# A change to a kernel

A Trainium2 kernel in raw Bass. Each change is traced through the code before it is run; then its result is given, and at the end why.

## The inputs

From the reference program:

~~~python
kernel_name = 'mk_gnn_preln_d1_gnn_r8_7c8c53'
_drawn_inputs = setup_inputs
def setup_inputs(seed: int=0):
    np.random.seed(seed)
    _w = jnp.asarray
    def _rec_inputs():
        import jax
        import jax.numpy as jnp
        _gk = jax.random.key(seed)
        x = -0.0005121 + 1.001 * jax.random.normal(jax.random.fold_in(_gk, 1), (6250, 64), jnp.float32)
        src = jax.random.randint(jax.random.fold_in(_gk, 2), (200000,), 0, 6250, jnp.int32)
        dst = jnp.minimum((6250 * jax.random.uniform(jax.random.fold_in(_gk, 3), (200000,)) ** 2.0).astype(jnp.int32), 49999)
        _o = jnp.argsort(dst, stable=True)
        src = src[_o]
        dst = dst[_o]
        edge_attr_64 = 0.000189758 + 1.00013 * jax.random.normal(jax.random.fold_in(_gk, 12), (200000, 64), jnp.float32)
        return (x, src, dst, edge_attr_64)
    x, src, dst, edge_attr_64 = _rec_inputs()
    def _L0_gnn_setup():
        import jax, jax.numpy as jnp
        import numpy as np
        N_NODES = 6250
        N_EDGES = 100000
        D_NODE = 64
        HID = 64
        N_TGT = 64
        def _init_linear(key, fan_in, fan_out):
            kw, kb = jax.random.split(key)
            bound = 1.0 / np.sqrt(fan_in)
            W = jax.random.uniform(kw, (fan_in, fan_out), minval=-bound, maxval=bound, dtype=jnp.float32)
            b = jax.random.uniform(kb, (fan_out,), minval=-bound, maxval=bound, dtype=jnp.float32)
            return (W, b)
        key = jax.random.key(seed)
        ks = jax.random.split(key, 8)
        x = jax.random.normal(ks[0], (N_NODES, D_NODE), dtype=jnp.float32)
        edge_index = jax.random.randint(ks[1], (2, N_EDGES), 0, N_NODES, dtype=jnp.int64)
        edge_attr = jax.random.normal(ks[2], (N_EDGES, HID), dtype=jnp.float32)
        u = jax.random.normal(ks[3], (1, 16), dtype=jnp.float32)
        batch = jnp.zeros((N_NODES,), dtype=jnp.int64)
        W1a, b1a = _init_linear(ks[4], D_NODE + HID, HID)
        W1b, b1b = _init_linear(ks[5], HID, HID)
        W2a, b2a = _init_linear(ks[6], D_NODE + HID, HID)
        W2b, b2b = _init_linear(ks[7], HID, N_TGT)
        return {'x': x, 'edge_index': edge_index, 'edge_attr': edge_attr, 'u': u, 'batch': batch, 'W1a': W1a, 'b1a': b1a, 'W1b': W1b, 'b1b': b1b, 'W2a': W2a, 'b2a': b2a, 'W2b': W2b, 'b2b': b2b}
    _L0_gnn_all = _L0_gnn_setup()
    _L0_gnn_in = {k: v for k, v in _L0_gnn_all.items() if k in ('u', 'W1a', 'b1a', 'W1b', 'b1b', 'W2a', 'b2a', 'W2b', 'b2b')}
    del _L0_gnn_all
    return {'x': x, 'src': src, 'dst': dst, 'edge_attr_64': edge_attr_64, 'L0_gnn_u': _L0_gnn_in['u'], 'L0_gnn_W1a': _L0_gnn_in['W1a'], 'L0_gnn_b1a': _L0_gnn_in['b1a'], 'L0_gnn_W1b': _L0_gnn_in['W1b'], 'L0_gnn_b1b': _L0_gnn_in['b1b'], 'L0_gnn_W2a': _L0_gnn_in['W2a'], 'L0_gnn_b2a': _L0_gnn_in['b2a'], 'L0_gnn_W2b': _L0_gnn_in['W2b'], 'L0_gnn_b2b': _L0_gnn_in['b2b']}
def setup_inputs(seed=0):
    import zlib
    import numpy as np
    out = dict(_drawn_inputs(seed))
    spreads = {}
    factors = {'edge_attr_64': 8.0,
     'L0_gnn_W1a': 6.748,
     'L0_gnn_b1a': 8.0,
     'L0_gnn_W1b': 2.915,
     'L0_gnn_b1b': 5.064,
     'L0_gnn_b2a': 5.473}
    for name, (base, spread) in spreads.items():
        noise = np.random.default_rng([zlib.crc32(name.encode()), seed]).standard_normal(out[name].shape)
        drawn = base * np.exp(spread * noise) if base else spread * noise
        out[name] = jnp.asarray(drawn.astype(out[name].dtype))
    for name, factor in factors.items():
        out[name] = (out[name] * factor).astype(out[name].dtype)
    return out
~~~

## The kernel

This version passes the check below. Parts that the changes do not touch are left out, as marked.

~~~python
import concourse.bass as bass
from concourse import mybir
from contextlib import ExitStack
N_NODES, D, N_EDGES = 6250, 64, 200000
P = 128
TPG = 6
SUB = 3
SIDES = TPG // SUB
PAIRS_G = TPG // 2
NPG = 4
GE = P * TPG
GROUPS = -(-N_EDGES // GE)
# ... lines 13 to 17 left out
BUCKETS = 10
UNITS = 5
PLACES = P // SIDES
BLOCKS = BUCKETS // SIDES
MACRO = 5
PER = BUCKETS // MACRO
NT = BUCKETS * UNITS
REAL = NT * P
NTURNS = -(-NT // NPG)
NTP = NTURNS * NPG
ROWS = REAL + P
TRASH = REAL
LOCAL = UNITS * P
W = D + 1
R = W + 1
BW = UNITS * W
# ... lines 34 to 41 stand in the diff
CONSTS = 14
POWER_STEP = 1 << 23
FIRST_POWER = (127 + 60) * POWER_STEP
SHIFT = 1.5 * 2.0 ** 23
MACROS = 28
DENSE = MACROS * MACRO
# ... lines 48 to 51 left out
BODY = tuple((t + 1) * EVEN // (DENSE - MACRO) - t * EVEN // (DENSE - MACRO) for t in range(DENSE - MACRO))
DG = DENSE + 1
DT = DG * TPG
FILLS = (((0, 0), (0, 1)), ((0, 2), (0, 3)), ((1, 0), (0, 4)), ((1, 1), (1, 2)), ((1, 3), (1, 4)))
CNT, DIG = D, W
MID = D + 4
LOW = MID + D
RW = LOW + D
PARTS = (0, MID, LOW)
# ... lines 61 to 75 left out
def done(n):
    return n + START
# ... lines 78 to 81 left out
class Count:
    def __init__(self, base, per=0, turn=None):
        self.base, self.per, self.turn = base, per, turn
    def plus(self, k):
        return Count(self.base + k, self.per, self.turn)
    def times(self, k, more=0):
        return self.base * k + more if self.turn is None else self.turn * (self.per * k) + (self.base * k + more)
    def value(self, more=0):
        return self.times(1, more)
    def mod(self, n):
        assert self.per % n == 0
        return self.base % n
# ... lines 94 to 101 left out
def gnn_kernel(nc, x, e_t, src_col, dst_col, src_row, dst_row, weights, row_biases, out):
    f32, i32, i16, bf16 = mybir.dt.float32, mybir.dt.int32, mybir.dt.int16, mybir.dt.bfloat16
# ... lines 104 to 106 left out
    with ExitStack() as ctx:
        def sb(name, shape, dt=f32):
            return ctx.enter_context(nc.sbuf_tensor(name, shape, dt))
# ... lines 110 to 113 left out
        def sems(names):
            return [sem(name) for name in names.split()]
# ... lines 116 to 120 left out
        power_i = sb("power_i", [P, 1], i32)
# ... lines 122 to 126 left out
        minus_b = sb("minus_b", [P, P], bf16)
# ... lines 128 to 165 left out
        at = n_masks + NTP * 3 * D // 2
        bucket = words(at, DT)
        iota_i = words(at + DT, LOCAL).bitcast(i32)
        earlier = at_st[:, 0, 0:P]
# ... lines 170 to 174 left out
        dsti = stage[:, 0:COLS].bitcast(i32)
        dsame = stage[:, COLS:COLS + TPG * RW].rearrange("p (t c) -> p t c", t=TPG)
# ... lines 177 to 181 left out
        base_i = sb("base_i", [P, ALL * SIDES], i32)
        wlane_i = sb("wlane_i", [P, 1], i32)
        wlane = sb("wlane", [P, 1])
        glow = sb("glow", [ROWP, 2, ROWG])
        glow_i = sb("glow_i", [ROWP, ROWG], i32)
        wide = sb("wide", [ROWP, ROWG])
        wides = sb("wides", [ROWP, 1])
        overs = sb("overs", [P, 1])
        fits = sb("fits", [P, 1])
        fits_i = sb("fits_i", [P, 1], i32)
        ids_i = src_t[:].bitcast(i32)
        et = [sb("et_s", [P, SR, GE // 2]), sb("et_d", [P, DR, GE // 2])]
        hots = [sb("hots_s", [P, 2, GE], bf16), sb("hots_d", [P, 2, GE], bf16)]
# ... lines 195 to 204 stand in the diff
        dsidx = sb("dsidx", [P, TPG], i32)
        z_ps = [pb(f"z_ps{b}", [P, 512]) for b in range(2)]
        c_ps = [pb(f"c_ps{b}", [P, 512]) for b in range(2)]
        l1_ps = [pb(f"l1_ps{b}", [P, 512]) for b in range(2)]
        l2_ps = [pb(f"l2_ps{b}", [P, 512]) for b in range(2)]
# ... lines 210 to 217 stand in the diff
        w_in, rowb_in, src_in, dst_in, dsrc_in, base_in = sems("w_in rowb_in src_in dst_in dsrc_in base_in")
        ids_out, bases_out, ptab_out, res_out = sems("ids_out bases_out ptab_out res_out")
        et_in, wp_in, ids_in = ([[sem(f"{n}_{k}{s}") for s in range(r)] for k, r in zip("sd", RING)] for n in ("et", "wp", "ids"))
        gathered = sems("gathered0 gathered1 gathered2")
        scattered = [sem(f"scattered{k}") for k in range(TABLES)]
# ... lines 223 to 232 left out
        hot_ready, z_ready, split_ready, zsum_ready = (sems(f"{n}_s {n}_d") for n in ("hot", "z", "split", "zsum"))
        same_ready, comb_ready, rows_ready, pick_ready, sidx_ready, groups_ended, parts_ready = sems(
            "same_ready comb_ready rows_ready pick_ready sidx_ready groups_ended parts_ready")
# ... lines 236 to 244 left out
        READS = (1, 3)
        def number(kind, g):
            return g.plus(0 if kind == DN else DENSE)
        def pipelined(eng, stages, straight=False):
            far = max(lead for lead, _ in stages)
            def step(b, t, peeled=False):
                for lead, stage in stages:
                    if not peeled or 0 <= t + lead < NTURNS:
                        stage((b + lead) % 2, t + lead)
# ... lines 254 to 263 left out
        with nc.Block() as block:
            @block.sync
            def _(sp):
# ... lines 267 to 280 left out
                sp.dma_start(base_i[:], bases.to_broadcast([P, ALL * SIDES])).then_inc(base_in, 16)
                def load_edges(kind, g):
                    slot = g.mod(RING[kind])
                    sp.dma_start(et[kind][:, slot, :], e_t[:, bass.ds(number(kind, g).times(GE // 2), GE // 2)]
                                 ).then_inc(et_in[kind][slot], 16)
                def load_ids(kind, g):
                    slot = g.mod(RING[kind])
                    src, dst = (ids[a:a + 1, bass.ds(number(kind, g).times(GE), GE)].to_broadcast([P, GE]) for a in range(2))
                    if kind == S:
                        sp.dma_start(ids_s[:, slot, 0, :], src).then_inc(ids_in[S][slot], 16)
                        sp.dma_start(ids_s[:, slot, 1, :], dst).then_inc(ids_in[S][slot], 16)
                    else:
                        sp.dma_start(ids_d[:, slot, :], dst).then_inc(ids_in[DN][slot], 16)
# ... lines 294 to 297 left out
                def load_windows(kind, g, bases_of):
                    slot = g.mod(RING[kind])
                    for side, base in enumerate(bases_of):
                        sp.dma_start(wp[kind][0:3 * WIN, slot, side, :], pieces[bass.ds(base, 3 * WIN), :]).then_inc(wp_in[kind][slot], 16)
# ... lines 302 to 312 left out
                for r, at in enumerate((1, 0)):
                    sp.wait_ge(row_ready[r], 1)
                    sp.dma_start(ids[at:at + 1, :].rearrange("a (p c) -> (a p) c", p=ROWP), row_16[r]).then_inc(ids_out, 16)
# ... lines 316 to 324 left out
                def refill(kind, g):
                    nxt = g.plus(RING[kind])
                    if kind == S:
                        sp.wait_ge(same_ready, done(g.value(1)))
                        sp.sem_inc(sp_past, 1)
                    sp.wait_ge(z_ready[kind], done(g.times(READS[kind], 1)))
# ... lines 331 to 349 left out
                sp.wait_ge(summed, done(PER * DENSE))
# ... lines 351 to 373 left out
            def _(pool):
                nc.gpsimd.memset(ident[:], 0.0).then_inc(consts_ready, 1)
                nc.gpsimd.iota(power_i[:], pattern=[[0, 1]], base=FIRST_POWER, channel_multiplier=-POWER_STEP).then_inc(consts_ready, 1)
                nc.gpsimd.iota(trash_i[:], pattern=[[0, 1]], base=TRASH, channel_multiplier=1).then_inc(consts_ready, 1)
                nc.gpsimd.iota(wlane_i[:], pattern=[[0, 1]], base=0, channel_multiplier=1).then_inc(consts_ready, 1)
                nc.gpsimd.iota(iota_i, pattern=[[1, LOCAL]], base=1, channel_multiplier=0).then_inc(consts_ready, 1)
# ... lines 380 to 383 left out
                nc.gpsimd.tensor_scalar(limit[:], power_i[:].bitcast(f32), 2.5, None, ALU.mult).then_inc(consts_ready, 1)
                nc.gpsimd.tensor_copy(trash[:], trash_i[:]).then_inc(consts_ready, 1)
                nc.gpsimd.tensor_scalar(wlane[:], wlane_i[:], 1.0 / 3, -1.0 / 3, ALU.mult, ALU.add).then_inc(consts_ready, 1)
# ... lines 387 to 389 left out
                nc.gpsimd.tensor_scalar(wlane[:], wlane[:], SHIFT, SHIFT, ALU.add, ALU.subtract).then_inc(consts_ready, 1)
# ... lines 391 to 393 left out
                def zero(k):
                    pool.dma_start(sums[k].rearrange("(p t) w -> p (t w)", p=P), dense[:, 0:ROWS * W // P]).then_inc(scattered[k], 16)
                nc.gpsimd.memset(dense[:], 0.0).then_inc(zeros_ready, 1)
                for kind in (S, DN):
# ... lines 398 to 404 left out
                def rest(b, m):
                    pool.wait_ge(high_ready, done(m + 1))
                    turn = xc[:, bass.ds(m * NPG, NPG), :]
                    nc.gpsimd.tensor_tensor(turn, turn, of_turn(m, 0), ALU.subtract).then_inc(rest_ready, 1)
                def low(b, m):
                    pool.wait_ge(mid_ready, done(m + 1))
                    nc.gpsimd.tensor_tensor(of_turn(m, 2), xc[:, bass.ds(m * NPG, NPG), :], of_turn(m, 1), ALU.subtract).then_inc(low_ready, 1)
# ... lines 412 to 414 left out
                    zero(k)
                pool.wait_ge(consts_ready, CONSTS)
                def scatter_rows(k, t, index, rows):
                    nc.gpsimd.indirect_dma_start(
                        out=sums[t][:, :], out_offset=bass.IndirectOffsetOnAxis(ap=index, axis=0),
# ... lines 420 to 426 stand in the diff
                        tile = Count(g.base * TPG + k, g.per * TPG, g.turn)
                        t, before = tile.mod(TABLES), tile.div(TABLES)
                        pool.wait_ge(scattered[t], before.times(16, 16))
                        pool.sem_inc(pool_past, 1)
                        scatter_rows(k, t, sidx[:, slot, k:k + 1], vv[:, slot, k, 0:W])
                    pool.sem_inc(groups_ended, 1)
                def gather(slot):
                    for k in range(TPG):
                        nc.gpsimd.indirect_dma_start(
                            out=grow[:, slot, k, :, :].rearrange("p c d -> p (c d)"), out_offset=None, in_=p_table[:, :],
                            in_offset=bass.IndirectOffsetOnAxis(ap=gidx[:, slot, k:k + 1], axis=0),
                        ).then_inc(gathered[slot], 16)
                pool.sem_inc(groups_ended, START - LAG)
# ... lines 440 to 442 left out
                with pool.If(fit == 1):
                    def cycle(s, n, t, routes, sums_too):
                        for k in range(n):
                            scatter(s.plus(k))
# ... lines 447 to 449 left out
                with pool.Else():
# ... lines 451 to 453 left out
                    def fetch(kind, g):
                        pool.wait_ge(gidx_ready[kind], done(g.value(1)))
                        pool.sem_inc(pool_past, 1)
                        gather(2 if kind == DN else g.mod(2))
                        if kind == DN:
                            pool.wait_ge(slots_ready, done(g.value()))
                            pool.dma_start(dsrc, ids[0:1, bass.ds(g.times(GE), GE)].to_broadcast([P, GE])).then_inc(dsrc_in, 16)
# ... lines 461 to 467 left out
                    def cycle(s, n, t, routes, sums_too):
                        ended = Count(s.base + min(t.base, DENSE), s.per + t.per, t.turn)
                        for k in range(1, n + 1):
                            if s.per or s.base + k < SPARSE:
                                fetch(S, s.plus(k))
                        if routes:
# ... lines 474 to 480 stand in the diff
                            pool.sem_inc(groups_ended, 1)
                        if routes:
                            pool.wait_ge(dsidx_ready, done(t.value(1)))
                            scatter_any(ended.plus(n), dsidx[:], lambda k: dsame[:, k, 0:W])
                            for at in range(TABLES):
                                pool.wait_ge(scattered[at], ended.plus(n + 1).times(16 * (TPG // TABLES), 16))
                            pool.sem_inc(dense_ended, 1)
                    fetch(S, Count(0))
                    fetch(DN, Count(0))
# ... lines 490 to 496 left out
                b2b = rowb[:, 1:2, :].to_broadcast([P, NTP, D])
                nc.gpsimd.tensor_tensor(xs[:], xs[:], b2b, ALU.add).then_inc(xb_ready, 1)
                pool.wait_ge(summed, done(PER * DENSE))
                for k in range(TABLES):
                    nc.gpsimd.memset(tab[k][:, NT * W:NTP * W], 0.0).then_inc(xb_ready, 1)
                pool.wait_ge(xb_ready, 1 + TABLES)
                pool.sem_inc(pool_sum, START)
                with pool.Fori(0, NTURNS) as m:
                    part = bass.ds(m * (NPG * W), NPG * W)
                    pool.wait_ge(tables_in, done(m + 1))
                    nc.gpsimd.tensor_tensor(tab[1][:, part], tab[1][:, part], tab[2][:, part], ALU.add).then_inc(pool_sum, 1)
            @block.scalar
            def _(act):
# ... lines 510 to 525 left out
                def h_keep(b, m):
                    act.wait_ge(ht_raw, done(m + 1))
                    nc.scalar.activation(ht[:, bass.ds(m * HALF, HALF)], t_ps[b][:, 0:HALF], ACT.Relu).then_inc(ht_kept, 1)
# ... lines 529 to 542 left out
                nc.scalar.activation(minus_b[:], ident[:], ACT.Copy, scale=-1.0).then_inc(ident_b_ready, 1)
                nc.scalar.activation(ident_b[:], ident[:], ACT.Copy).then_inc(ident_b_ready, 1)
                act.wait_ge(wc_raw, 1)
                nc.scalar.activation(wcq[:], c_ps[0][:, 0:P + 1], ACT.Copy).then_inc(wc_ready, 1)
                def main(fit):
                    def split(kind, g, r):
                        if r == 0 and not fit:
                            act.wait_ge(zsum_ready[kind], done(g.times(3, 3)))
# ... lines 551 to 561 stand in the diff
                        act.wait_ge(routing, done(t.times(len(FILLS), f + 1)))
                        bank = l1_ps[f % 2][:, 0:2 * RW].rearrange("p (i c) -> p i c", c=RW)
                        if fit:
                            for half in range(SIDES):
                                first, second = (bucket_at(side, block, half) for side, block in FILLS[f])
                                on = slice(half * PLACES, (half + 1) * PLACES)
                                ins = nc.scalar.activation(
                                    routed[on, t.div(MACRO).mod(2), first:second + 1:second - first, t.mod(MACRO), :], bank[on, :, :], ACT.Copy)
                            ins.then_inc(routed_ready, 1)
                            return
                        tiles = [side * SUB + block for side, block in FILLS[f] if block < SUB]
                        if f == 0:
                            act.wait_ge(dense_ended, done(t.value()))
                        if not tiles:
                            act.wait_ge(routed_ready, done(t.times(len(FILLS), f)))
# ... lines 577 to 580 left out
                        act.wait_ge(u_raw, done(i + 1))
                        nc.scalar.activation(ht[:, bass.ds(i * HALF, HALF)], l2_ps[i % 2][:, 0:HALF], ACT.Identity,
                                             bias=wts[:, C_B2A:C_B2A + 1]).then_inc(u_ready, 1)
                    def cycle(s, n, t, routes, sums_too):
                        if n:
                            keep_rows(s)
# ... lines 587 to 596 stand in the diff
                    split(S, Count(0), 0)
                    for r in range(3):
                        split(DN, Count(0), r)
                    cycles(cycle)
                act.wait_ge(flag_ready, 1)
                fit = act.value_load(fits_i[0:1, 0:1], min_val=0, max_val=1)
# ... lines 603 to 610 left out
                def hidden(b, m):
                    act.wait_ge(hsum_ready, done(m + 1))
                    nc.scalar.activation(hid_st[:, b, :], hid_st[:, b, :], ACT.Relu).then_inc(hid_ready, 1)
                def met_rows(b, m):
                    act.wait_ge(added, done(m + 1))
                    act.wait_ge(met_raw, done(m - 1))
                    count = total[:, bass.ds(m * NPG, NPG), D:W].to_broadcast([P, NPG, D])
# ... lines 618 to 620 left out
            def _(dve):
                steps = [0]
                def step(ins):
                    steps[0] += 1
                    ins.then_inc(dve_step, 1)
                    dve.wait_ge(dve_step, steps[0])
# ... lines 627 to 633 left out
                for kind in (S, DN):
                    nc.vector.memset(r3[kind][:, :, W:MID], 0.0).then_inc(ones_ready, 1)
                    nc.vector.memset(r3[kind][:, :, CNT:W], 1.0).then_inc(ones_ready, 1)
                dve.wait_ge(consts_ready, CONSTS)
                power = power_i[:].bitcast(f32).rearrange("p (a b) -> p a b", a=1).to_broadcast([P, TPG, 1])
                dve.wait_ge(ones_ready, 7)
                nc.vector.tensor_copy(r3[S][:, :, W:R], power).then_inc(ones_ready, 1)
# ... lines 641 to 648 left out
                def row_sum(b, m):
# ... lines 650 to 652 left out
                    nc.vector.tensor_reduce(of(m, 0), xs[:, bass.ds(m * NPG, NPG), :], AX.X, ALU.add).then_inc(sum_ready, 1)
                def centre(b, m):
                    dve.wait_ge(sum_ready, done(m + 1))
                    nc.vector.scalar_tensor_tensor(out=xc[:, bass.ds(m * NPG, NPG), :], in0=on_rows(m, 0), scalar=-1.0 / D,
                                                   in1=xs[:, bass.ds(m * NPG, NPG), :], op0=ALU.mult,
                                                   op1=ALU.add).then_inc(xc_ready, 1)
                def square_sum(b, m):
                    dve.wait_ge(sq_ready, done(m + 1))
                    nc.vector.tensor_reduce(of(m, 1), sq[b].rearrange("p (t d) -> p t d", d=D), AX.X, ALU.add).then_inc(var_ready, 1)
# ... lines 662 to 669 left out
                def p_keep(b, m):
                    dve.wait_ge(p_raw, done(m + 1))
                    nc.vector.tensor_tensor(xc[:, bass.ds(m * NPG, NPG), :],
                                            z_ps[b][:, 0:NPG * D].rearrange("p (t d) -> p t d", d=D),
                                            rowb[:, 0:1, :].to_broadcast([P, NPG, D]), ALU.add).then_inc(p_ready, 1)
# ... lines 675 to 679 left out
                nc.vector.tensor_reduce(wides[:], wide[:], AX.X, ALU.add).then_inc(wides_ready, 1)
# ... lines 681 to 695 left out
                side = [slice(k * SUB * DG, (k + 1) * SUB * DG) for k in range(SIDES)]
# ... lines 697 to 700 left out
                nc.vector.tensor_scalar(place[:, side[0]], bucket[:, side[0]], float(PLACES), 1.0, ALU.mult, ALU.add)
                step(nc.vector.tensor_scalar(place[:, side[1]], place[:, side[1]], float(PLACES), float(PLACES + 1), ALU.mult, ALU.add))
                for b in range(BUCKETS):
# ... lines 704 to 706 left out
                    for k, bank in enumerate((l2_ps[b % 2], l1_ps[b % 2])):
                        chosen = masks[:, b, k * SUB:(k + 1) * SUB, :].rearrange("p k g -> p (k g)").bitcast(mybir.dt.uint16)
                        ins = nc.vector.copy_predicated(pos[:, side[k]], chosen, bank[:, 0:SUB * DG])
                    ins.then_inc(ranks_kept, 1)
                dve.wait_ge(ranks_kept, BUCKETS)
                step(nc.vector.tensor_reduce(overs[:], pos, AX.X, ALU.max))
                step(nc.vector.tensor_scalar(overs[:], overs[:], PLACES - 0.5, None, ALU.is_gt))
                dve.sem_inc(wides_ready, 1)
                step(nc.vector.tensor_tensor(pos, pos, place, ALU.add))
                dve.wait_ge(base_in, 16)
                step(nc.vector.tensor_scalar(basew[:], base_i[:], 1.0 / 3, None, ALU.mult))
                step(nc.vector.tensor_scalar(basew[:], basew[:], SHIFT, SHIFT, ALU.add, ALU.subtract))
                step(nc.vector.tensor_scalar(basew[:], basew[:], wlane[:, 0:1], None, ALU.add))
                dve.wait_ge(fits_raw, 1)
                step(nc.vector.tensor_scalar(fits[:], c_ps[1][:, 0:1], 0.0, None, ALU.is_equal))
                nc.vector.tensor_copy(fits_i[:], fits[:]).then_inc(flag_ready, 1)
                nc.vector.scalar_tensor_tensor(out=digits[:, :, :, 0], in0=by_tile(bucket), scalar=-float(UNITS), in1=by_tile(column),
                                               op0=ALU.mult, op1=ALU.add)
                step(nc.vector.tensor_scalar(digits[:, :, :, 1], by_tile(lane), 1.0, None, ALU.add))
                dve.wait_ge(flag_ready, 1)
                dve.wait_ge(src_ready, 2)
# ... lines 728 to 733 stand in the diff
                        ins = nc.vector.tensor_scalar(hots[kind][:, g.mod(2), half], dst[:, half],
                                                      basew[:, bass.ds(number(kind, g).times(SIDES, k), 1)], None, ALU.is_equal)
                    ins.then_inc(hot_ready[kind], 1)
                def same_src(g):
                    dve.wait_ge(comb_ready, done(g.value(-1)))
                    for k in range(TPG):
                        ins = nc.vector.tensor_scalar(same[:, g.mod(2), k, :], ids_s[:, g.mod(SR), 0, k * P:(k + 1) * P],
                                                      srcf[:, bass.ds(number(S, g).times(TPG, k), 1)], None, ALU.is_equal)
                    ins.then_inc(same_ready, 1)
                def split_rows(g):
                    dve.wait_ge(split_ready[S], done(g.value(1)))
                    for r in range(2):
                        at = PARTS[r]
# ... lines 747 to 765 stand in the diff
                    ins.then_inc(slots_ready, 1)
                def locals_of(n):
                    macro, k = n.div(MACRO), n.mod(MACRO)
                    dve.wait_ge(routed_ready, done(macro.times(len(FILLS) * MACRO, len(FILLS) * MACRO)))
                    rows = routed[:, macro.mod(2), PER * k:PER * (k + 1), :, :]
                    nc.vector.scalar_tensor_tensor(out=local[:, n.mod(2), :].rearrange("p (b g) -> p b g", b=PER), in0=rows[:, :, :, DIG],
                                                   scalar=float(P), in1=rows[:, :, :, DIG + 1],
                                                   op0=ALU.mult, op1=ALU.add).then_inc(local_ready, 1)
                def nodes(n, h):
                    dve.wait_ge(local_ready, done(n.value(1)))
                    for g in range(h * MACRO, (h + 1) * MACRO):
                        nc.vector.tensor_scalar(oh2[:, g, :], iota[:], local[:, n.mod(2), g:g + 1], None,
                                                ALU.is_equal).then_inc(nodes_ready, 1)
                def add_sums(n, h):
                    first = (PER * n.mod(MACRO) + h) * BW
                    dve.wait_ge(summing, done(n.times(BUCKETS, MACRO * (h + 1))))
                    part = dense[:, first:first + BW]
                    nc.vector.tensor_tensor(part, l2_ps[h][:, 0:BW], part, ALU.add).then_inc(summed, 1)
                def fast():
                    def cycle(s, n, t, routes, sums_too):
                        now = t.plus(-MACRO)
                        if sums_too:
                            nodes(now, 1)
                        if n:
                            pick_first(s)
                        if n and (s.per or s.base + 2 < SPARSE):
                            hot(S, s.plus(2))
# ... lines 793 to 804 stand in the diff
                            add_sums(now, 1)
                    for k in range(TABLES):
                        dve.wait_ge(scattered[k], 16)
                    for kind in (S, DN):
                        hot(kind, Count(0))
                    same_src(Count(0))
                    slots(Count(0))
                    for kind in (S, DN):
                        hot(kind, Count(1))
# ... lines 814 to 816 left out
                def general():
                    def index(kind, g):
                        slot = 2 if kind == DN else g.mod(2)
                        nc.vector.tensor_scalar(gidx[:, slot, :], dsti[:, bass.ds(number(kind, g).times(TPG), TPG)], 1.0, None,
                                                ALU.mult).then_inc(gidx_ready[kind], 1)
                    def add(kind, g):
                        slot = 2 if kind == DN else g.mod(2)
                        z = z_ps[kind][:, 0:TPG * D].rearrange("p (t d) -> p t d", d=D)
                        dve.wait_ge(z_ready[kind], done(g.times(READS[kind], 1)))
                        dve.wait_ge(gathered[slot], g.times(16 * TPG, 16 * TPG) if kind == DN else g.div(2).times(16 * TPG, 16 * TPG))
                        for c in range(3):
                            if c:
                                dve.wait_ge(zsum_ready[kind], done(g.times(3, c)))
                            nc.vector.tensor_tensor(z, z, grow[:, slot, :, c, :], ALU.add).then_inc(zsum_ready[kind], 1)
                    def same_slots(t):
                        dve.wait_ge(routing, done(t.times(len(FILLS))))
# ... lines 833 to 837 left out
                    def dense_rows(t):
                        dve.wait_ge(routed_ready, done(t.times(len(FILLS), len(FILLS))))
                        for r in (1, 2):
                            nc.vector.tensor_tensor(dsame[:, :, 0:D], dsame[:, :, 0:D], dsame[:, :, PARTS[r]:PARTS[r] + D],
                                                    ALU.add).then_inc(dsum_ready, 1)
                            dve.wait_ge(dsum_ready, done(t.times(2, r)))
                        nc.vector.scalar_tensor_tensor(out=dpick[:], in0=dsame[:, :, W], scalar=limit[:, 0:1],
                                                       in1=src_t[:, bass.ds(t.times(TPG), TPG)], op0=ALU.is_lt,
                                                       op1=ALU.mult).then_inc(dpick_ready, 1)
                        dve.wait_ge(dpick_ready, done(t.value(1)))
                        nc.vector.tensor_scalar(dsidx[:], dpick[:], trash[:, 0:1], None, ALU.add).then_inc(dsidx_ready, 1)
                    def cycle(s, n, t, routes, sums_too):
                        following = n and (s.per or s.base + 1 < SPARSE)
                        if following:
                            index(S, s.plus(1))
                        if routes:
                            index(DN, t.plus(1))
                        if sums_too:
                            dve.sem_inc(nodes_ready, BUCKETS)
                        if following:
                            add(S, s.plus(1))
                        if n:
                            pick_first(s)
                        if n and (s.per or s.base + 2 < SPARSE):
                            hot(S, s.plus(2))
                            same_src(s.plus(2))
                        if following:
# ... lines 865 to 872 stand in the diff
                            dve.sem_inc(summed, PER)
                    dve.wait_ge(ids_out, 32)
                    dve.wait_ge(ptab_out, 16 * len(P_PARTS))
# ... lines 876 to 882 stand in the diff
                    for k in range(2):
                        for kind in (S, DN):
                            hot(kind, Count(k))
                        same_src(Count(k))
                    same_slots(Count(0))
                    for kind in (S, DN):
                        add(kind, Count(0))
# ... lines 890 to 896 left out
                def add_dense(b, m):
                    part = bass.ds(m * (NPG * W), NPG * W)
                    dve.wait_ge(tables_in, done(m + 1))
                    nc.vector.tensor_tensor(tab[0][:, part], tab[0][:, part], dense[:, part], ALU.add).then_inc(part_added, 1)
                def add_tables(b, m):
                    part = bass.ds(m * (NPG * W), NPG * W)
                    dve.wait_ge(part_added, done(m + 1))
                    dve.wait_ge(pool_sum, done(m + 1))
                    nc.vector.tensor_tensor(tab[0][:, part], tab[0][:, part], tab[1][:, part], ALU.add).then_inc(added, 1)
# ... lines 906 to 918 left out
                def ustar(b, m):
                    block = ht[:, bass.ds(m * HALF, HALF)]
                    dve.wait_ge(met_raw, done(m + 1))
                    nc.vector.scalar_tensor_tensor(out=block, in0=met_ps[b][:, 0:HALF], scalar=wcq[:, P:P + 1], in1=block,
                                                   op0=ALU.mult, op1=ALU.add).then_inc(ustar_ready, 1)
                def hidden_sum(b, m):
# ... lines 925 to 927 left out
                    nc.vector.tensor_tensor(hid_st[:, b, :], z_ps[b][:, 0:HALF], ht[:, bass.ds(m * HALF, HALF)],
                                            ALU.add).then_inc(hsum_ready, 1)
                def result(b, m):
                    dve.wait_ge(res_raw, done(m + 1))
                    nc.vector.tensor_tensor(xc[:, bass.ds(m * NPG, NPG), :],
                                            c_ps[b][:, 0:NPG * D].rearrange("p (t d) -> p t d", d=D),
                                            xs[:, bass.ds(m * NPG, NPG), :], ALU.add).then_inc(res_ready, 1)
                dve.wait_ge(u_ready, done(NTURNS))
                dve.wait_ge(summed, done(PER * DENSE))
# ... lines 937 to 940 left out
            def _(pe):
# ... lines 942 to 969 left out
                pe.wait_ge(masks_ready, BUCKETS)
                for b in range(BUCKETS):
                    if b > 1:
                        pe.wait_ge(ranks_kept, b - 1)
                    def count(bank, at, weights, k, n, start=False):
                        return nc.tensor.matmul(bank[:, at * DG:(at + n) * DG], weights,
                                                masks[:, b, k:k + n, :].rearrange("p k g -> p (k g)"),
                                                start=start, stop=True, skip_group_check=True)
                    for side, bank in enumerate((l2_ps[b % 2], l1_ps[b % 2])):
                        count(bank, 0, earlier_b[:], side * SUB, SUB, start=True)
                        for before in range(1, SUB):
                            ins = count(bank, before, ones_b[:], side * SUB, SUB - before)
                    ins.then_inc(ranks_raw, 1)
                pe.wait_ge(wides_ready, 2)
                nc.tensor.matmul(c_ps[1][:, 0:1], ones[0:ROWP, :], wides[:], start=True, stop=False)
                nc.tensor.matmul(c_ps[1][:, 0:1], ones[:], overs[:], start=False, stop=True).then_inc(fits_raw, 1)
# ... lines 986 to 989 left out
                def z(kind, g):
                    slot = g.mod(RING[kind])
                    pe.wait_ge(et_in[kind][slot], g.div(RING[kind]).times(16, 16))
                    for j in range(PAIRS_G):
                        nc.tensor.matmul(z_ps[kind][:, j * P:(j + 1) * P], et[kind][:, slot, j * P:(j + 1) * P],
                                         wts[:, C_W1A_BOT:C_W1A_BOT + P], start=j == 0, stop=True, skip_group_check=True)
                    pe.wait_ge(wp_in[kind][slot], g.div(RING[kind]).times(16 * SIDES, 16 * SIDES))
                    pe.wait_ge(hot_ready[kind], done(g.value(1)))
                    for k in range(TPG):
                        t = nc.tensor.matmul(z_ps[kind][:, k * D:(k + 1) * D], hots[kind][:, g.mod(2), k * P:(k + 1) * P],
                                             wp[kind][:, slot, k // SUB, :], start=False, stop=True, skip_group_check=True)
# ... lines 1001 to 1007 stand in the diff
                    pe.wait_ge(same_ready, done(g.value(1)))
                    pe.wait_ge(parts_ready, done(g.times(2, 2)))
                    pe.wait_ge(rows_ready, done(g.value(-1)))
# ... lines 1011 to 1017 stand in the diff
                    if f == 0:
                        pe.wait_ge(slots_ready, done(t.value(1)))
                        pe.wait_ge(split_ready[DN], done(t.times(3, 3)))
                    pe.wait_ge(routed_ready, done(t.times(len(FILLS), max(0, f - 1))))
# ... lines 1022 to 1028 stand in the diff
                    rows = routed[:, n.div(MACRO).mod(2), PER * n.mod(MACRO) + h, g % MACRO, :]
                    pe.wait_ge(nodes_ready, done(n.times(BUCKETS, g + 1)))
                    if g % MACRO == 0:
                        pe.wait_ge(summed, done(n.times(PER, h - 1)))
                    for u in range(UNITS):
                        for r in range(3):
                            w = D if r else W
                            ins = nc.tensor.matmul(l2_ps[h][:, u * W:u * W + w], oh2[:, g, u * P:(u + 1) * P],
                                                   rows[:, PARTS[r]:PARTS[r] + w], start=g % MACRO == 0 and u == 0 and r == 0, stop=True,
# ... lines 1038 to 1045 left out
                for kind in (S, DN):
                    z(kind, Count(0))
                for r in range(2):
                    take_off(DN, Count(0), r)
                def cycle(s, n, t, routes, sums_too):
                    now = t.plus(-MACRO)
                    def sums_of(*chunks):
                        if sums_too:
                            for g in chunks:
                                sum_nodes(now, g)
                    if n:
# ... lines 1057 to 1075 stand in the diff
                    if t.per == 0 and t.base == MACRO - 1:
                        pe.wait_ge(u_ready, done(NTURNS))
                cycles(cycle)
                pe.wait_ge(rows_ready, done(SPARSE))
                pe.wait_ge(summed, done(PER * DENSE))
                pe.wait_ge(routed_ready, done(len(FILLS) * DENSE))
                pe.wait_ge(split_ready[DN], done(3 * DG))
# ... lines 1083 to 1089 left out
                def hidden(b, m):
                    pe.wait_ge(at_ready, done(m + 1))
                    pe.wait_ge(hsum_ready, done(m - 1))
                    nc.tensor.matmul(z_ps[b][:, 0:HALF], wcq[:, 0:P], at_st[:, b, :], start=True, stop=True).then_inc(hid_raw, 1)
# ... lines 1094 to 1138 left out
~~~

## The check

Each version is built for the chip and then run in the instruction-level simulator with its race detector on. The run must end, and the outputs must be finite and agree with the reference within bounds. A version can fail by a data race, a semaphore race, a deadlock, NaN or inf, wrong values, a read of memory that it has not written, or a refusal by the build. The simulator fills memory that was never written with NaN and refuses most reads of bytes that still belong to an earlier tile.

## Change 1, to the kernel above

~~~diff
--- before.py
+++ after.py
@@ -34,8 +34,10 @@
 PAD_NODE = N_NODES
 TABLES = 3
 LAG = 2
-SR = 4
+SR = 3
 DR = 2
+VR = 4
+MR = 2
 WIN = P // 3
 START = 8
 EPS = 1e-5
@@ -195,10 +197,10 @@
         wp = [sb("wp_s", [P, SR, SIDES, D], bf16), sb("wp_d", [P, DR, SIDES, D], bf16)]
         ids_d = sb("ids_d", [P, DR, GE], i16)
         same = sb("same", [P, 2, TPG, P], bf16)
-        r3 = [sb("r3_s", [P, TPG, RW]), sb("r3_d", [P, TPG, RW])]
+        r3 = [sb("r3_s", [P, TPG, RW]), sb("r3_d", [P, MR * TPG, RW])]
         pick = sb("pick", [P, 2, TPG])
-        sidx = sb("sidx", [P, SR, TPG], i32)
-        vv = sb("vv", [P, SR, TPG, R])
+        sidx = sb("sidx", [P, VR, TPG], i32)
+        vv = sb("vv", [P, VR, TPG, R])
         local = sb("local", [P, 2, BUCKETS])
         gidx = sb("gidx", [P, 3, TPG], i32)
         dpick = sb("dpick", [P, TPG])
@@ -210,8 +212,11 @@
         t_ps, met_ps = l1_ps, l2_ps
         S, DN = 0, 1
         RING = [SR, DR]
-        def halves(kind):
-            return r3[kind][:].bitcast(bf16)[:, :, 1::2]
+        def rows3(kind, g):
+            at = g.mod(MR) * TPG if kind == DN else 0
+            return r3[kind][:, at:at + TPG, :]
+        def halves(kind, g):
+            return rows3(kind, g).bitcast(bf16)[:, :, 1::2]
         x_in = [sem(f"x_in{k}") for k in range(len(X_PARTS))]
         sums_in = [sem(f"sums_in{c}") for c in range(len(CHUNKS))]
         rows_in = [sem(f"rows_in{r}") for r in range(2)]
@@ -420,7 +425,7 @@
                         in_=rows, in_offset=None, compute_op=ALU.add,
                     ).then_inc(scattered[t], 16)
                 def scatter(g):
-                    slot = g.mod(SR)
+                    slot = g.mod(VR)
                     pool.wait_ge(sidx_ready, done(g.value(1)))
                     pool.wait_ge(rows_ready, done(g.value(1)))
                     for k in range(TPG):
@@ -474,7 +479,7 @@
                             fetch(DN, t.plus(1))
                         for k in range(n):
                             g = s.plus(k)
-                            slot = g.mod(SR)
+                            slot = g.mod(VR)
                             pool.wait_ge(sidx_ready, done(g.value(1)))
                             pool.wait_ge(rows_ready, done(g.value(1)))
                             scatter_any(ended.plus(k), sidx[:, slot, :], lambda k: vv[:, slot, k, 0:W])
@@ -551,11 +556,11 @@
                         else:
                             act.wait_ge(z_ready[kind], done(g.times(READS[kind], r + 1)))
                         z = z_ps[kind][:, 0:TPG * D].rearrange("p (t d) -> p t d", d=D)
-                        nc.scalar.activation(r3[kind][:, :, PARTS[r]:PARTS[r] + D], z, ACT.Relu).then_inc(split_ready[kind], 1)
+                        nc.scalar.activation(rows3(kind, g)[:, :, PARTS[r]:PARTS[r] + D], z, ACT.Relu).then_inc(split_ready[kind], 1)
                     def keep_rows(g):
                         act.wait_ge(comb_ready, done(g.value(1)))
-                        act.wait_ge(groups_ended, done(g.value(1 - SR)))
-                        nc.scalar.activation(vv[:, g.mod(SR), :, :],
+                        act.wait_ge(groups_ended, done(g.value(1 - VR)))
+                        nc.scalar.activation(vv[:, g.mod(VR), :, :],
                                              c_ps[g.mod(2)][:, 0:TPG * R].rearrange("p (t w) -> p t w", w=R),
                                              ACT.Copy).then_inc(rows_ready, 1)
                     def keep_routed(t, f):
@@ -587,10 +592,10 @@
                         if n and (s.per or s.base + 1 < SPARSE):
                             split(S, s.plus(1), 0)
                         if routes:
-                            for f in range(len(FILLS)):
+                            for f, r in enumerate((0, None, 1, None, 2)):
+                                if r is not None:
+                                    split(DN, t.plus(1), r)
                                 keep_routed(t, f)
-                            for r in range(3):
-                                split(DN, t.plus(1), r)
                         if not sums_too:
                             for i in range(3 * t.base, min(3 * t.base + 3, NTURNS)):
                                 u_keep(i)
@@ -728,6 +733,8 @@
                 def hot(kind, g):
                     slot = g.mod(RING[kind])
                     dve.wait_ge(ids_in[kind][slot], g.div(SR).times(32, 32) if kind == S else g.div(DR).times(16, 16))
+                    if g.base >= 2:
+                        dve.wait_ge(z_ready[kind], done(g.plus(-2).times(READS[kind], 1)))
                     dst = ids_s[:, slot, 1, :] if kind == S else ids_d[:, slot, :]
                     for k in range(SIDES):
                         half = slice(k * SUB * P, (k + 1) * SUB * P)
@@ -747,19 +754,19 @@
                         if r:
                             dve.wait_ge(parts_ready, done(g.times(2, 1)))
                         nc.vector.tensor_tensor(r3[S][:, :, PARTS[r + 1]:PARTS[r + 1] + D], r3[S][:, :, at:at + D],
-                                                halves(S)[:, :, at:at + D], ALU.subtract).then_inc(parts_ready, 1)
+                                                halves(S, g)[:, :, at:at + D], ALU.subtract).then_inc(parts_ready, 1)
                 def pick_first(g):
-                    b, slot = g.mod(2), g.mod(SR)
+                    b, slot = g.mod(2), g.mod(VR)
                     dve.wait_ge(rows_ready, done(g.value(1)))
                     nc.vector.scalar_tensor_tensor(out=pick[:, b, :], in0=vv[:, slot, :, W], scalar=limit[:, 0:1],
                                                    in1=src_t[:, bass.ds(number(S, g).times(TPG), TPG)], op0=ALU.is_lt,
                                                    op1=ALU.mult).then_inc(pick_ready, 1)
                     dve.wait_ge(pick_ready, done(g.value(1)))
-                    dve.wait_ge(groups_ended, done(g.value(1 - SR)))
+                    dve.wait_ge(groups_ended, done(g.value(1 - VR)))
                     nc.vector.tensor_scalar(sidx[:, slot, :], pick[:, b, :], trash[:, 0:1], None, ALU.add).then_inc(sidx_ready, 1)
                 def slots(t):
                     dve.wait_ge(routing, done(t.times(len(FILLS))))
-                    nc.vector.tensor_copy(r3[DN][:, :, DIG:DIG + 2],
+                    nc.vector.tensor_copy(rows3(DN, t)[:, :, DIG:DIG + 2],
                                           digits.rearrange("p k g c -> p k (g c)")[:, :, bass.ds(t.times(2), 2)])
                     for k in range(TPG):
                         ins = nc.vector.tensor_scalar(oh1[:, k, :], iota[:], pos[:, bass.ds(t.value(k * DG), 1)], None, ALU.is_equal)
@@ -793,12 +800,13 @@
                             same_src(s.plus(2))
                         if n and (s.per or s.base + 1 < SPARSE):
                             split_rows(s.plus(1))
+                        if routes:
+                            hot(DN, t.plus(2))
                         if sums_too:
                             add_sums(now, 0)
                         if routes:
                             slots(t.plus(1))
-                            hot(DN, t.plus(2))
-                        if now.per or -1 <= now.base < DENSE - 1:
+                        if -1 <= now.base < DENSE - 1:
                             locals_of(now.plus(1))
                             nodes(now.plus(1), 0)
                         if sums_too:
@@ -865,8 +873,8 @@
                             split_rows(s.plus(1))
                         if routes:
                             hot(DN, t.plus(2))
+                            add(DN, t.plus(1))
                             dense_rows(t)
-                            add(DN, t.plus(1))
                             same_slots(t.plus(1))
                         if sums_too:
                             dve.wait_ge(summing, done(t.times(BUCKETS, BUCKETS - MACRO * BUCKETS)))
@@ -876,7 +884,8 @@
                     step(nc.vector.memset(basew[:], -1.0))
                     step(nc.vector.memset(oh1[:], 0.0))
                     step(nc.vector.memset(words(0, n_routed + n_oh2), 0.0))
-                    step(nc.vector.tensor_copy(r3[DN][:, :, W:R], power))
+                    powers = power_i[:].bitcast(f32).rearrange("p (a b) -> p a b", a=1).to_broadcast([P, MR * TPG, 1])
+                    step(nc.vector.tensor_copy(r3[DN][:, :, W:R], powers))
                     dve.wait_ge(dst_in, 16)
                     for kind in (S, DN):
                         index(kind, Count(0))
@@ -1001,7 +1010,7 @@
                     t.then_inc(z_ready[kind], 1)
                 def take_off(kind, g, r):
                     pe.wait_ge(split_ready[kind], done(g.times(3, r + 1)))
-                    nc.tensor.matmul(z_ps[kind][:, 0:TPG * D], minus_b[:], halves(kind)[:, :, PARTS[r]:PARTS[r] + D],
+                    nc.tensor.matmul(z_ps[kind][:, 0:TPG * D], minus_b[:], halves(kind, g)[:, :, PARTS[r]:PARTS[r] + D],
                                      start=False, stop=True, skip_group_check=True).then_inc(z_ready[kind], 1)
                 def combine(g):
                     b = g.mod(2)
@@ -1011,7 +1020,7 @@
                     for k in range(TPG):
                         for r in range(3):
                             n = D if r else R
-                            t = nc.tensor.matmul(c_ps[b][:, k * R:k * R + n], same[:, b, k, :], halves(S)[:, k, PARTS[r]:PARTS[r] + n],
+                            t = nc.tensor.matmul(c_ps[b][:, k * R:k * R + n], same[:, b, k, :], halves(S, g)[:, k, PARTS[r]:PARTS[r] + n],
                                                  start=r == 0, stop=r == 2)
                     t.then_inc(comb_ready, 1)
                 def route(t, f):
@@ -1022,7 +1031,7 @@
                     for i, (side, block) in enumerate(FILLS[f]):
                         for k in range(side * SUB, (side + 1) * SUB):
                             ins = nc.tensor.matmul(l1_ps[f % 2][:, i * RW:(i + 1) * RW], oh1[:, k, block * P:(block + 1) * P],
-                                                   halves(DN)[:, k, :], start=k == side * SUB, stop=k == (side + 1) * SUB - 1)
+                                                   halves(DN, t)[:, k, :], start=k == side * SUB, stop=k == (side + 1) * SUB - 1)
                     ins.then_inc(routing, 1)
                 def sum_nodes(n, g):
                     h = g // MACRO
@@ -1057,19 +1066,22 @@
                         combine(s)
                     if n and (s.per > 0 or s.base + 1 < SPARSE):
                         z(S, s.plus(1))
-                    for f, chunks in enumerate(((0,), (1,), (2, 3), (4,), ())):
-                        if routes:
-                            route(t, f)
-                        sums_of(*chunks)
                     if routes:
                         z(DN, t.plus(1))
-                    sums_of(5, 6)
-                    if routes:
+                        route(t, 0)
+                        sums_of(0)
+                        route(t, 1)
                         take_off(DN, t.plus(1), 0)
-                    sums_of(7, 8)
-                    if routes:
+                        sums_of(1)
+                        route(t, 2)
+                        sums_of(2, 3)
                         take_off(DN, t.plus(1), 1)
-                    sums_of(9)
+                        route(t, 3)
+                        sums_of(4)
+                        route(t, 4)
+                        sums_of(5, 6, 7, 8, 9)
+                    else:
+                        sums_of(*range(BUCKETS))
                     if not sums_too:
                         for i in range(3 * t.base, min(3 * t.base + 3, NTURNS)):
                             u(i)
~~~

### Trace

1. Hunks in order.
- Constants: `SR` 4 to 3; new `VR = 4`, `MR = 2`.
- Allocations: `r3_d` becomes `[P, MR * TPG, RW]`; `sidx`, `vv` use `VR`; `et_s`, `wp_s` shrink with `SR`.
- `rows3(kind, g)` picks the half of `r3[DN]` by `g.mod(MR)`; `halves` takes `g`.
- Pool `scatter` and the general cycle: slot `g.mod(VR)`.
- ACT `split` writes `rows3`; `keep_rows` uses `VR`.
- ACT cycle: `split(DN, t+1, r)` placed before `keep_routed(t, f)` for f = 0, 2, 4.
- DVE `hot`: new wait on `z_ready[kind]`.
- `split_rows`, `pick_first`, `slots`: new names.
- DVE fast: `hot(DN, t+2)` moved up; `now.per or` dropped.
- DVE general: `add(DN, t+1)` before `dense_rows(t)`; `powers` covers 12 tiles.
- PE `take_off`, `combine`, `route` take `halves(kind, g)`.
- PE cycle: `z(DN, t+1)` first, take-offs among the routes.

2. `Count.mod` asserts `self.per % n == 0`. Does `SR = 3` break it? `load_edges`, `z`, `hot` and `same_src` call `g.mod(SR)`. The passing code calls `mod(4)` on S counts and `tile.mod(TABLES)` with per times 6, which says nothing about divisibility of `s.per` by 3. The change drops `now.per or` and tests `g.base >= 2`, which suits straight counts with per 0, where the assertion holds. `cycles` is left out, so the printed lines do not decide this.

3. The dropped `now.per or`. With straight counts the old condition reduced to `-1 <= now.base < DENSE - 1`, i.e. now+1 in 0..139. In a hardware loop, `now.base` is the first trip's value, `t.base - 5`, and `sums_too` begins at t = 5, so a looped body starting there has base 0 or above, inside the range. `locals_of` and `nodes` are still emitted in either reading.

4. `r3[DN]` initial contents. `memset(r3[kind][:, :, W:MID], 0.0)` and `memset(r3[kind][:, :, CNT:W], 1.0)` index `:` on the tile axis, so all 12 tiles are filled, and `ones_ready` keeps its count. RW = 68 + 64 + 64 = 196. `route` reads `halves(DN, t)[:, k, :]`, all 196 columns: 0:64, 68:132, 132:196 from `split`, 64 and 65:68 from the memsets, DIG = 65:67 from `slots`. In general mode column 65 gets `powers` over `[P, 12, 1]`, matching `r3[DN][:, :, W:R]`. Half 1 is first written by `split(DN, 1, r)` and `slots(1)` in cycle 0, and first read by `route(1, 0)` behind `slots_ready >= done(2)` and `split_ready[DN] >= done(6)`. No unwritten column reaches the PE.

5. Reuse of a half. `split(DN, t+1, 0)` writes half (t+1) mod 2, last read by `route(t-1, 0..4)`. It waits `z_ready[DN] >= done(3(t+1)+1)`, raised by the last matmul of `z(DN, t+1)`, issued after `route(t-1, 4)`. The Trainium skill, "TensorE: Matmul & The Clock Gate", states that matmuls complete in program order. ACT has also passed `routing >= done(5t)` in `keep_routed(t-1, 4)`. For t = 1: `z_ready >= done(7)`, `routing >= done(5)`. `slots(t+1)` waits `routing >= done(5(t+1))`, later than needed, and `oh1` keeps that guard.

6. `z_ps[DN]` overwrite. `z(DN, t+1)` starts with `start=j == 0` at the head of cycle t. Can it hit ACT's last read, `split(DN, t, 2)`? The wait `split_ready[DN] >= done(3t+3)` sits in `route(t, 0)`, which used to precede `z(DN, t+1)` and now follows it. The printed body of `z` waits only on `et_in`, then `wp_in` and `hot_ready` after the first three matmuls. What has the PE waited on earlier? In cycle t-1: `take_off(DN, t, 1)` waits `split_ready >= done(3t+2)`, one short. `route(t-1, 4)` waits `routed_ready >= done(5(t-1)+3)`, i.e. `keep_routed(t-1, 2)`. ACT's order in cycle t-1 is split0, keep0, keep1, split1, keep2, keep3, split2, keep4, so keep2 precedes split2 and does not cover it.

7. Other paths to the PE before `z(DN, t+1)`. `combine(s)` waits `rows_ready >= done(s-1)`, a `keep_rows` two groups back, at the head of an earlier ACT cycle. `z(S, s+1)` waits `hot_ready[S]`, raised in DVE's cycle t-1 before anything depending on split2. `sums_of(5..9)` waits `nodes_ready` from `nodes(now, 1)`, at the head of DVE's cycle t-1, and `summed >= done(2n)`, the previous cycle's last sum. `et_in[DN]` for group t+1 comes from `refill`, behind `z_ready[DN] >= done(3(t-1)+1)`, a PE count.

8. Numbers for t = 0. ACT's prologue runs `split(DN, Count(0), r)` for r = 0, 1, 2; r = 2 waits `z_ready[DN] >= done(3)`, raised by `take_off(DN, 0, 1)`, then reads `z_ps[1][:, 0:384]`. The PE, after that take-off, runs `combine(0)` if n, `z(S, 1)`, then `z(DN, 1)`, writing `z_ps[1][:, 0:128]`. `combine(0)` waits on `same_ready`, `parts_ready >= done(2)` (from `split(S, 0, 0)`, before the DN splits) and `rows_ready >= done(-1)`. `hot_ready[DN] >= done(2)` comes from the DVE prologue. Nothing names `split_ready[DN] >= done(3)`. The write and ACT's read of that bank are unordered, and t = 6, 7, ... repeat it; for t - 1 = 4 the `u_ready` wait covers one turn only. The Trainium skill, "PSUM — Partial Sum Buffer", calls a TensorE write beside a ScalarE read of one bank a collision.

9. Deadlock in the new interleave? Cycle t: PE `z(DN, t+1)` needs `hot(DN, t+1)` from DVE cycle t-1. split0 follows; `take_off(.., 0)` needs split0, which is ACT's first DN step. keep0 needs `route(t, 0)`; `route(t, 2)` needs `routed_ready >= done(5t+1)`, keep0. split1 needs take-off 0; take-off 1 needs split1, after keep1, which needs `route(t, 1)`, already issued. `route(t, 4)` needs keep2. DVE `hot(DN, t+2)` waits `done(3t+1)`, from `z(DN, t)`, long past; `add_sums(now, 0)` needs chunk 4; `slots(t+1)` needs `route(t, 4)`, issued before chunk 5, whose `summed` wait belongs to the earlier cycle. The chain has no loop.

10. `hots[DN]` slot: `hot(DN, t+2)` writes slot t mod 2, read by `z(DN, t)`; the new wait `done(3t+1)` is exactly that matmul group. For S, `done(g-1)` is `z(S, g-2)`. `ids_in` with `g.div(3).times(32, 32)`: g = 3 waits 64 on slot 0, the second pair of loads. `vv` and `sidx` retain four slots with `done(g.value(1 - VR))`. SBUF: `r3_d` grows 6 × 196 × 4 = 4704 bytes, while `et_s` drops 1536 and `wp_s` 256; the total cannot be formed.

11. Ranking. The unordered overwrite of `z_ps[1]` by `z(DN, 1)` against `split(DN, 0, 2)` stands on printed lines and arises at the first cycle on every schedule, as no semaphore chain links the two. A build refusal from `mod(3)` or space would come earlier but depends on omitted lines. The forecast is a data race on the PSUM bank `z_ps[DN]`.

Verdict before the run: it fails with a data race (chance of passing: 10 in 100).

### Result

The version failed with a data race.

~~~text
PsumBankConflict: PSUM bank conflict (core 0): PE WRITE(z_ps1) and the earlier Activation READ(z_ps1) both use PSUM bank 1, partitions 0-31, and nothing orders them: the earlier instruction is Activation instruction #77 and engine PE is only synchronized with Activation instructions through #76.
Prior Instruction I-27891 : ACT Activation wait:S[z_d]>=11 out=[dt.float32@r3_d_set+132:[[2352, 128], [196, 6], [1, 64]]] in=[dt.float32@z_ps1_set:[[512, 128], [1, 384]], 0, 1, 0] func=ActivationFunctionType.Relu  update:S[split_d]++1
Current Instruction I-50037 :  PE Matmult wait:S[et_d1]>=16 out=[dt.float32@z_ps1_set:[[512, 128], [1, 128]]] in=[dt.float32@wts_set:[[770, 128], [1, 128]], dt.float32@et_d_set+384:[[768, 128], [1, 128]]] start_tensor_calc=True stop_tensor_calc=True tile_size=(128, 128) tile_position=(0, 0) 
~~~

## Trying a fix

Step 8 found this fault. Activation #77, waiting `z_d>=11`, is `split(DN, 0, 2)`; the `et_d1` matmult is `z(DN, 1)` overwriting its bank. PE knows Activation only through #76. The repair must place `split_ready[DN] >= done(3t + 3)` before `z(DN, t+1)`, where the bank is reused.

~~~diff
--- before.py
+++ after.py
@@ -1068,4 +1068,5 @@
                         z(S, s.plus(1))
                     if routes:
+                        pe.wait_ge(split_ready[DN], done(t.times(3, 3)))
                         z(DN, t.plus(1))
                         route(t, 0)
~~~

The wait counts `split(DN, t, 2)`, the last read of the bank, issued in Activation's preceding cycle and fed by a take-off that PE issued earlier, so no loop arises. The next increment needs `z(DN, t+1)`, after the wait, so the semaphore stays ordered. The similar wait in `route` remains harmless. No space or count changes. The risk is a second fault in left-out loops or in the `mod(3)` slots, which the first race may have hidden. Chance of passing: 83 in 100.

The patched version passed the check.

The run confirms the cure: `z(DN, t+1)` now waits for ACT's last read of its bank, in the check; the patched version was not run on a chip. It gives up only the faulty overlap, and leaves the wait inside `route` redundant. The forecast's "issued in Activation's preceding cycle" is false for t = 0, where `split(DN, 0, 2)` stands in ACT's prologue.

## Why change 1 failed

The rule, from the message and the Trainium skill, "PSUM — Partial Sum Buffer": two engines on one bank and quadrant need a semaphore between them. In the passing kernel `route(t, 0)` preceded `z(DN, t+1)`, so its inner wait guarded the overwrite too.

A chip would be harmed whenever the two overlap (not run): that page reports a collision error and wrong reads, and the matmul also overwrites columns that ACT has yet to read.

The trace in hindsight. Steps 6 and 8 decided it, and both hold for the reported pair. Step 4 is false in one point: half 1 is first read not by `route(1, 0)` but by `take_off(DN, t.plus(1), 0)` in cycle 0, behind `split_ready[DN] >= done(4)`. Its conclusion stands, since that take-off reads only columns 0:64, which `split(DN, 1, 0)` has written.

Steps 2 and 3 rested on the left-out `cycles`; step 7 rested partly on left-out lines of `refill`, and step 8 on those of the PE's prologue. The run reached the simulator, so neither `mod(3)` nor SBUF space refused the build. The patched version keeps the interleave and the dropped `now.per or`, which bears out the conclusions of steps 3, 4, 5, 9 and 10 in the simulator, on the branch of `fit` that these inputs take. Step 8's repeat for later t was never run without the wait; for t = 1 to 4 the left-out body of `u` has waits that order those turns. The trace named no second fault, and the patched version showed none.

To carry over. When a reordering moves a matmul that overwrites a PSUM bank ahead of another helper call on the PE, list the waits inside that helper and check whether one of them was the only guard for another engine's last access to that bank.
